# A change to a kernel

A Trainium2 kernel in Tile for eight cores. Each change is traced through the code before it is run; then its result is given, and at the end why.

## The inputs

From the reference program:

~~~python
kernel_name = 'mk_conv_preact_d2_conv_nhwc512_r4_dd1042'
_drawn_inputs = setup_float32
def setup_float32(seed: int=0):
    np.random.seed(seed)
    _w = jnp.asarray
    def _rec_inputs():
        import jax
        import jax.numpy as jnp
        _gk = jax.random.key(0)
        x = -0.0002091 + 1 * jax.random.normal(jax.random.fold_in(_gk, 1), (16, 28, 28, 128), jnp.float32)
        return x
    x = _rec_inputs()
    def _L0_conv_setup():
        import jax, jax.numpy as jnp
        import numpy as np
        from jax import lax
        NUM_GROUPS = 32
        key = jax.random.key(0)
        kx, kw = jax.random.split(key)
        B, H, Wd, Cin = (16, 28, 28, 128)
        filters = 128
        x = jax.random.normal(kx, (B, H, Wd, Cin), dtype=jnp.float32)
        W = jax.random.normal(kw, (3, 3, Cin // NUM_GROUPS, filters), dtype=jnp.float32) * 0.05
        return {'x': x, 'W': W}
    _L0_conv_all = _L0_conv_setup()
    _L0_conv_in = {k: v for k, v in _L0_conv_all.items() if k in ('W',)}
    del _L0_conv_all
    def _L1_conv_setup():
        import jax, jax.numpy as jnp
        import numpy as np
        DIM = 128
        HEADS = 16
        HEAD_DIM = DIM // HEADS
        K = 7
        R = (K - 1) // 2
        SCALE = HEAD_DIM ** (-0.5)
        key = jax.random.key(0)
        k0, k1, k2, k3 = jax.random.split(key, 4)
        x = jax.random.normal(k0, (8, 56, 56, DIM), jnp.float32)
        w_qkv = jax.random.normal(k1, (DIM, 3 * DIM), jnp.float32) * 0.02
        b_qkv = jnp.zeros((3 * DIM,), jnp.float32)
        rpb = jax.random.normal(k2, (HEADS, 2 * K - 1, 2 * K - 1), jnp.float32) * 0.02
        w_proj = jax.random.normal(k3, (DIM, DIM), jnp.float32) * 0.02
        b_proj = jnp.zeros((DIM,), jnp.float32)
        return {'x': x, 'w_qkv': w_qkv, 'b_qkv': b_qkv, 'rpb': rpb, 'w_proj': w_proj, 'b_proj': b_proj}
    _L1_conv_all = _L1_conv_setup()
    _L1_conv_in = {k: v for k, v in _L1_conv_all.items() if k in ('w_qkv', 'b_qkv', 'rpb', 'w_proj', 'b_proj')}
    del _L1_conv_all
    return {'x': x, 'L0_conv_W': _L0_conv_in['W'], 'L1_conv_w_qkv': _L1_conv_in['w_qkv'], 'L1_conv_b_qkv': _L1_conv_in['b_qkv'], 'L1_conv_rpb': _L1_conv_in['rpb'], 'L1_conv_w_proj': _L1_conv_in['w_proj'], 'L1_conv_b_proj': _L1_conv_in['b_proj']}
def setup_float32(seed=0):
    import zlib
    import numpy as np
    out = dict(_drawn_inputs(seed))
    spreads = {'L1_conv_b_qkv': (0.0, 0.416), 'L1_conv_b_proj': (0.0, 0.1)}
    factors = {'L1_conv_w_qkv': 8.0, 'L1_conv_rpb': 8.0, 'L1_conv_w_proj': 2.697}
    for name, (base, spread) in spreads.items():
        noise = np.random.default_rng([zlib.crc32(name.encode()), seed]).standard_normal(out[name].shape)
        drawn = base * np.exp(spread * noise) if base else spread * noise
        out[name] = jnp.asarray(drawn.astype(out[name].dtype))
    for name, factor in factors.items():
        out[name] = (out[name] * factor).astype(out[name].dtype)
    return out
def setup_inputs():
    return {k: jnp.asarray(v).astype(jnp.bfloat16) for k, v in setup_float32(0).items()}
~~~

## The kernel

This version passes the check below. Lines that stand in the diff are not repeated here, as marked.

~~~python
import numpy as np
import ml_dtypes
import concourse.bass as bass
import concourse.tile as tile
from concourse import mybir
from concourse.libnrt import (
    TRN2_NUM_CORES_PER_NODE,
    PhysicalAddress,
    get_dma_mask_from_physical,
    logical_to_physical_core_id,
)
BF = mybir.dt.bfloat16
F32 = mybir.dt.float32
ACT = mybir.ActivationFunctionType
OP = mybir.AluOpType
SCALE = 8.0 ** -0.5
IOFF = 44
IW = 188
NK = 121
BANDS = [(0, 8, 0, 0), (8, 4, 5, 1), (12, 4, 9, 1), (16, 4, 13, 1), (20, 8, 17, 2)]
NQ = [8, 4, 8]
SLOTS = [
    [(0, 0)],
    [(0, 1), (0, 2)],
    [(0, 4)],
    [(0, 3), (1, 0)],
    [(1, 1), (1, 2), (1, 3), (2, 1)],
    [(1, 4), (2, 0)],
    [(2, 2), (2, 3), (3, 1), (3, 2)],
    [(2, 4), (3, 0)],
    [(3, 4), (4, 1)],
    [(4, 0)],
    [(4, 2), (4, 3)],
    [(4, 4)],
    [(3, 3)],
]
BLOCKS = [(0, 8), (8, 13)]
PIECES = [(0, 448), (448, 336)]
def input_shard_spec():
    return {"x": (("core_a", "core_b", "hbm"), None, None, None)}
def _start(t, q):
    return max(0, q - 3) if t == 0 else (q if t == 1 else min(q, 4))
def _shift(t, q):
    return 6 - q if t == 0 else 3 - q
def _consts():
    c = np.zeros((128, 0), np.float32)
    where = {}
    def put(name, a):
        nonlocal c
        full = np.zeros((128, a.shape[1]), np.float32)
        full[: a.shape[0]] = a
        where[name] = (c.shape[1], a.shape[1])
        c = np.concatenate([c, full], axis=1)
# ... lines 54 to 68 stand in the diff
    for t in range(3):
        for q in range(NQ[t]):
            s = _start(t, q)
            cm[:, off] = (kc >= s) & (kc < s + 7)
            off += 1
    put("cm", cm)
    for lo in range(7):
        base = 0 if lo < 3 else (2 if lo < 5 else 4)
        m = np.zeros((99, IW))
        for r in range(99):
            dh = r // 11 + base
# ... lines 80 to 92 stand in the diff
        for d in range(8):
            sel[r, s, 32 * g + 8 * j + d] = 1
    put("sel", sel.reshape(128, 1024))
    return c.astype(ml_dtypes.bfloat16), where
def kernel(tc, ins, outs):
    nc = tc.nc
    x, W = ins["x"], ins["L0_conv_W"]
    wqkv, bqkv = ins["L1_conv_w_qkv"], ins["L1_conv_b_qkv"]
    rpb, wproj, bproj = ins["L1_conv_rpb"], ins["L1_conv_w_proj"], ins["L1_conv_b_proj"]
    out = outs[0]
    carr, where = _consts()
    cdram = nc.inline_tensor(carr, name="ctab")
    gdram = nc.inline_tensor(
        (np.equal.outer(np.arange(128) // 4, np.arange(128) // 4) * 0.25).astype(np.float32), name="gtab"
    )
# ... lines 108 to 198 stand in the diff
            q = nr * nq
            ps = psS.tile([128, 2, 512], F32, name="es", tag="S")
            for r in range(nr):
                dsh = _shift(rt, r)
                lo = _start(rt, r) + dsh
                k = 0 if lo < 3 else (1 if lo < 5 else 2)
                s = IOFF + 11 * (dsh - 2 * k)
                l = C(f"i{lo}", 99)[:, s : s + 121]
                for hh in range(2):
                    o = ps[0:NK, hh, 0 : 8 * q].rearrange("p (h q) -> p h q", q=q)[:, :, r * nq : r * nq + nq]
                    c0 = coff[t] + hh * 8 * nq
                    nc.tensor.matmul(o, l, tT[k][0:99, c0 : c0 + 8 * nq], start=True, stop=True)
            e = cp.tile([128, 16, q], BF, name=f"E{rt}{t}")
            nc.scalar.copy(e[0:NK].rearrange("p (a h) q -> p a (h q)", a=2), ps[0:NK, :, 0 : 8 * q])
            ET[rt, t] = e
        def gn(src, outs_, eps):
            st = wp.tile([128, 2, 6], F32, name="st")
            for h in range(2):
# ... lines 217 to 227 stand in the diff
            nc.vector.tensor_tensor(sq[:], gs[:, 0:1], gs[:, 0:1], OP.mult)
            ve = wp.tile([128, 1], F32, name="ve")
            nc.vector.scalar_tensor_tensor(ve[:], gs[:, 1:2], eps, sq[:], OP.add, OP.subtract)
            rs = wp.tile([128, 1], F32, name="rs")
            nc.gpsimd.tensor_tensor(rs[:], ve[:], mhalf[:], OP.pow)
            for dst, ln in outs_:
                nc.vector.tensor_scalar(dst, ln, gs[:, 0:1], rs[:], OP.subtract, OP.mult)
        xT, x1, xn2, kT, qb, at, xs = [], [], [], [], [], [], []
        for i in range(2):
            xT.append(cp.tile([128, 784], BF, name=f"xT{i}"))
            x1.append(cp.tile([128, 784], BF, name=f"x1{i}"))
            xn2.append(cp.tile([128, 28, 28], BF, name=f"xn2{i}"))
            kT.append(cp.tile([128, 5, 308], BF, name=f"kT{i}"))
            xs.append(cp.tile([128, 5, 28, 11], BF, name=f"xs{i}"))
            qb.append(cp.tile([128, 8, 28, 28], BF, name=f"qb{i}"))
            at.append(cp.tile([128, 28, 28], BF, name=f"at{i}"))
        def pre1(i):
            pt = psW.tile([128, 7, 112], BF, name="xtp", tag="w")
            for k in range(7):
# ... lines 247 to 280 stand in the diff
                nc.tensor.matmul(pq[:], wq[:, 0:128], xn2[i][:, sl, :], start=True, stop=True)
                nc.scalar.activation(
                    qT[:, 392 * h : 392 * h + 392],
                    pq[:].rearrange("c a b -> c (a b)"),
                    ACT.Identity,
                    bias=bqf[:, 0:1],
                    scale=SCALE,
                )
            for h in range(8):
# ... lines 290 to 298 stand in the diff
                    r, c = tiles[a + u]
                    kr, kc = BANDS[r][2], BANDS[c][2]
                    nc.tensor.matmul(
                        pv[0:NK, u, :],
                        xs[i][:, c].rearrange("c a b -> c (a b)")[:, 11 * kr : 11 * kr + NK],
                        wq[:, 256:384],
                        start=True,
                        stop=True,
                    )
                dst = bass.AP(
                    vm[i].tensor if hasattr(vm[i], "tensor") else vm[i][:].tensor,
                    vm[i][0:NK, a].offset,
                    [vm[i][0:NK].ap[0], [128, 4 * n], [40, 4], [1, 8]],
                )
                src = pv[0:NK, 0:n, :].rearrange("p t (g j d) -> p (t g) j d", j=4, d=8)
                nc.scalar.copy(dst, src)
        brow = cp.tile([1, 128], BF, name="brow")
        def make_brow():
# ... lines 317 to 393 stand in the diff
            nc.vector.tensor_copy(Rb[:], R[:])
            nq = 64 * (ns - 1) + (16 if ns < 8 else 64)
            Os = wp.tile([128, 512], BF, name="Os")
            nc.scalar.copy(Os[:, 0:nq], O[:, 0:nq])
            pr = psW.tile([128, 512], F32, name="pr", tag="w")
            for s in range(ns):
                nc.tensor.matmul(
                    pr[:, 64 * s : 64 * s + 64],
                    C("sel")[:, 128 * s : 128 * s + 128],
                    Rb[:],
                    start=True,
# ... lines 405 to 422 stand in the diff
            po = psW.tile([112, 4, 128], F32, name="po", tag="w")
            a2 = at[i][:].rearrange("c a b -> c (a b)")[:, t0 : t0 + n].rearrange("c (p k) -> c p k", k=k)
            x2 = x1[i][:, t0 : t0 + n].rearrange("c (p k) -> c p k", k=k)
            for u in range(k):
                nc.tensor.matmul(po[:, u, :], a2[:, :, u], wpj[:], start=True, stop=False)
                nc.tensor.matmul(po[:, u, :], x2[:, :, u], C("ident"), start=False, stop=False)
# ... lines 429 to 462 stand in the diff
                        sem = cc.sems[2 * i + b]
                        ov = out.rearrange("(r i) h w c -> i r (h w) c", i=2)[i][:, t0 : t0 + n, :].rearrange(
                            "r (p k) c -> p r (k c)", k=k
                        )
                        if rank:
                            dst_phys = logical_to_physical_core_id(
                                arm.logical - rank, arm.node_id_4, trn_type="TRN2"
                            )
                            pa = PhysicalAddress.from_phys(dst_phys)
                            mask = get_dma_mask_from_physical(arm.pa.phys, dst_phys)
                            cc.remote_dma(
                                land[:, rank, cs],
                                res[:, cs],
                                remote_sem=sem,
                                pid=pa.pnc,
                                routing_id=pa.rid,
                                dma_engine_mask=mask,
                            )
                        else:
                            inc = 0
                            for r in range(1, 8):
# ... lines 484 to 490 stand in the diff
~~~

## The check

Each version is built for the chip and then run in the instruction-level simulator with its race detector on. The run must end, and the outputs must be finite and agree with the reference within bounds. A version can fail by a data race, a semaphore race, a deadlock, NaN or inf, wrong values, a read of memory that it has not written, or a refusal by the build. The simulator fills memory that was never written with NaN and refuses most reads of bytes that still belong to an earlier tile. Tile gives a tile its slot at its first write; tiles of one tag take their slots in the order in which the code first writes them, while other ready work may be reordered; a deadlock over slots is found when the kernel is built.

## Change 1, to the kernel above

~~~diff
--- before.py
+++ after.py
@@ -54,15 +54,16 @@
     p = np.arange(128)
     put("ident", np.eye(128))
     put("blk", (p[:, None] // 4 == p[None, :] // 4).astype(np.float32))
+    put("rep", (np.arange(4)[:, None] == p[None, :] % 4).astype(np.float32))
     put("qm", ((p[:, None] // 8) % 8 == np.arange(8)[None, :]).astype(np.float32))
     put("one", np.ones((128, 128)))
-    z = np.zeros((128, 63))
-    z[:, 31] = 1
-    put("z", z)
-    zr = np.zeros((128, 4, 32))
-    for j in range(4):
-        zr[:, j, 16 + j :: 4] = 1
-    put("zr", zr.reshape(128, 128))
+    ts = np.zeros((117, 11, 99))
+    for sh in range(-4, 7):
+        for m in range(99):
+            b = m % 11 + sh
+            if 0 <= b < 13:
+                ts[m // 11 * 13 + b, sh + 4, m] = 1
+    put("ts", ts.reshape(117, 1089))
     cm = np.zeros((99, 20))
     kc = np.arange(99) % 11
     off = 0
@@ -80,13 +81,13 @@
             if lo <= dh <= lo + 6:
                 m[r, r + IOFF] = 1
         put(f"i{lo}", m)
-    ts = np.zeros((117, 11, 99))
-    for sh in range(-4, 7):
-        for m in range(99):
-            b = m % 11 + sh
-            if 0 <= b < 13:
-                ts[m // 11 * 13 + b, sh + 4, m] = 1
-    put("ts", ts.reshape(117, 1089))
+    z = np.zeros((128, 63))
+    z[:, 31] = 1
+    put("z", z)
+    zr = np.zeros((128, 4, 32))
+    for j in range(4):
+        zr[:, j, 16 + j :: 4] = 1
+    put("zr", zr.reshape(128, 128))
     sel = np.zeros((128, 8, 128))
     for r in range(128):
         g, s, j = r // 32, (r % 32) // 4, r % 4
@@ -108,91 +109,103 @@
     with (
         tc.tile_pool(name="const", bufs=1) as cp,
         tc.tile_pool(name="work", bufs=2) as wp,
-        tc.tile_pool(name="pp", bufs=3) as pp,
+        tc.tile_pool(name="pp", bufs=5) as pp,
         tc.tile_pool(name="psS", bufs=2, space=bass.MemoryType.PSUM) as psS,
         tc.tile_pool(name="psO", bufs=1, space=bass.MemoryType.PSUM) as psO,
         tc.tile_pool(name="psW", bufs=2, space=bass.MemoryType.PSUM) as psW,
     ):
         land = cp.tile([112, 8, 14 * 128], BF, name="land")
         res = cp.tile([112, 14 * 128], BF, name="res")
-        xt = []
-        for i in range(2):
-            t = cp.tile([112, 7, 128], BF, name=f"xt{i}")
-            nc.sync.dma_start(out=t[:], in_=x[i].rearrange("h w c -> (h w) c").rearrange("(p k) c -> p k c", k=7))
-            xt.append(t)
         nconst = carr.shape[1]
         ct = cp.tile([128, nconst], BF, name="ct")
         def C(name, rows=128):
             o, n = where[name]
             return ct[0:rows, o : o + n]
-        split = where["i0"][0]
-        nc.scalar.dma_start(out=ct[:, 0:split], in_=cdram[:, 0:split])
+        e1, e2 = where["ts"][0], where["i0"][0]
+        xt = []
+        for i in range(2):
+            xt.append(cp.tile([112, 7, 128], BF, name=f"xt{i}"))
         rp = cp.tile([16, 169], BF, name="rp")
-        nc.scalar.dma_start(out=rp[:], in_=rpb.rearrange("n a b -> n (a b)"))
         gm = cp.tile([128, 128], F32, name="gm")
-        nc.scalar.dma_start(out=gm[:], in_=gdram[:, :])
-        wc = cp.tile([128, 9, 128], BF, name="wc")
-        wsrc = W.rearrange("a b i o -> i (a b) o")
-        for g in range(32):
-            eng = nc.gpsimd if g % 2 else nc.sync
-            eng.dma_start(out=wc[4 * g : 4 * g + 4], in_=wsrc)
-        nc.scalar.dma_start(out=ct[:, split:], in_=cdram[:, split:])
+        w4 = cp.tile([4, 9, 128], BF, name="w4")
         wq = cp.tile([128, 384], BF, name="wq")
+        wpj = cp.tile([128, 128], BF, name="wpj")
+        bq = cp.tile([128, 3], BF, name="bq")
+        bp = cp.tile([1, 128], BF, name="bp")
+        def ldx(i):
+            nc.sync.dma_start(
+                out=xt[i][:], in_=x[i].rearrange("h w c -> (h w) c").rearrange("(p k) c -> p k c", k=7)
+            )
+        ldx(0)
+        nc.scalar.dma_start(out=ct[:, 0:e1], in_=cdram[:, 0:e1])
+        nc.gpsimd.dma_start(out=rp[:], in_=rpb.rearrange("n a b -> n (a b)"))
+        nc.scalar.dma_start(out=w4[:], in_=W.rearrange("a b i o -> i (a b) o"))
+        nc.sync.dma_start(out=gm[:], in_=gdram[:, :])
+        nc.sync.dma_start(out=ct[:, e1:e2], in_=cdram[:, e1:e2])
+        nc.scalar.dma_start(out=ct[:, e2:], in_=cdram[:, e2:])
+        ldx(1)
         nc.sync.dma_start(out=wq[:], in_=wqkv[:, :])
-        wpj = cp.tile([128, 128], BF, name="wpj")
+        nc.sync.dma_start(out=bq[:], in_=bqkv.rearrange("(a p) -> p a", p=128))
         nc.sync.dma_start(out=wpj[:], in_=wproj[:, :])
-        bq = cp.tile([128, 3], BF, name="bq")
-        nc.gpsimd.dma_start(out=bq[:], in_=bqkv.rearrange("(a p) -> p a", p=128))
-        bp = cp.tile([1, 128], BF, name="bp")
         nc.sync.dma_start(out=bp[:], in_=bproj.rearrange("(a p) -> a p", a=1))
-        vm = []
+        xnp, vm = [], []
         for i in range(2):
-            t = cp.tile([128, 25, 4, 4, 32], BF, name=f"vm{i}")
-            nc.gpsimd.memset(t[:].rearrange("p t g j c -> p (t g j c)").bitcast(mybir.dt.uint32), 0)
-            vm.append(t)
-        xnp = []
+            xnp.append(cp.tile([128, 30, 30], BF, name=f"xnp{i}"))
+            vm.append(cp.tile([128, 25, 4, 4, 32], BF, name=f"vm{i}"))
+        mhalf = cp.tile([128, 1], F32, name="mhalf")
+        nc.gpsimd.memset(mhalf[:], -0.5)
         for i in range(2):
-            t = cp.tile([128, 30, 30], BF, name=f"xnp{i}")
-            nc.gpsimd.memset(t[:].rearrange("p a b -> p (a b)").bitcast(mybir.dt.uint32), 0)
-            xnp.append(t)
-        mhalf = cp.tile([128, 1], F32, name="mhalf")
-        nc.vector.memset(mhalf[:], -0.5)
+            nc.gpsimd.memset(xnp[i][:].rearrange("p a b -> p (a b)").bitcast(mybir.dt.uint32), 0)
+        def zero_vm(i):
+            for r in range(5):
+                nc.gpsimd.memset(
+                    vm[i][:, 5 * r : 5 * r + 5].rearrange("p t g j c -> p (t g j c)").bitcast(mybir.dt.uint32), 0
+                )
         wd = cp.tile([128, 9, 128], BF, name="wd")
-        nc.vector.tensor_tensor(wd[:], wc[:], C("blk").unsqueeze(1).broadcast_to([128, 9, 128]), OP.mult)
+        def make_wd():
+            for a in range(3):
+                pw = psW.tile([128, 3, 128], F32, name="pw", tag="w")
+                nc.tensor.matmul(
+                    pw[:], C("rep", 4), w4[:, 3 * a : 3 * a + 3, :], start=True, stop=True
+                )
+                nc.vector.tensor_tensor(
+                    wd[:, 3 * a : 3 * a + 3, :], pw[:], C("blk").unsqueeze(1).broadcast_to([128, 3, 128]), OP.mult
+                )
         bqf = cp.tile([128, 3], F32, name="bqf")
-        nc.vector.tensor_scalar(bqf[:, 0:1], bq[:, 0:1], SCALE, None, OP.mult)
-        nc.vector.tensor_copy(bqf[:, 1:3], bq[:, 1:3])
-        rT = []
-        for k, b in enumerate((0, 2, 4)):
-            pt = psW.tile([128, 16], BF, name="rtp", tag="w")
-            nc.tensor.transpose(pt[0:117, :], rp[:, 13 * b : 13 * b + 117], C("ident", 16)[:, 0:16])
-            t = cp.tile([128, 16], BF, name=f"rT{k}")
-            nc.vector.tensor_copy(t[0:117, :], pt[0:117, :])
-            rT.append(t)
+        def make_bq():
+            nc.vector.tensor_scalar(bqf[:, 0:1], bq[:, 0:1], SCALE, None, OP.mult)
+            nc.vector.tensor_copy(bqf[:, 1:3], bq[:, 1:3])
+        rT, tT = [], []
         coff = [0, 8 * 16, 12 * 16]
         qoff = [0, 8, 12]
-        tT = []
-        for k in range(3):
-            pt = psW.tile([128, 320], F32, name="ttp", tag="w")
-            for t in range(3):
-                nq = NQ[t]
-                for q in range(nq):
-                    s = 99 * (4 + _shift(t, q))
-                    o = pt[0:99, coff[t] : coff[t] + 16 * nq].rearrange("p (n q) -> p n q", q=nq)[:, :, q]
-                    nc.tensor.matmul(o, C("ts", 117)[:, s : s + 99], rT[k][0:117, :], start=True, stop=True)
-            e = wp.tile([128, 320], BF, name="tte")
-            nc.scalar.activation(e[0:99, :], pt[0:99, :], ACT.Exp)
-            tt = cp.tile([128, 320], BF, name=f"tT{k}")
-            for t in range(3):
-                nq = NQ[t]
-                sl = slice(coff[t], coff[t] + 16 * nq)
-                nc.vector.tensor_tensor(
-                    tt[0:99, sl].rearrange("p (n q) -> p n q", q=nq),
-                    e[0:99, sl].rearrange("p (n q) -> p n q", q=nq),
-                    C("cm", 99)[:, qoff[t] : qoff[t] + nq].unsqueeze(1).broadcast_to([99, 16, nq]),
-                    OP.mult,
-                )
-            tT.append(tt)
+        def make_T():
+            for k, b in enumerate((0, 2, 4)):
+                pt = psW.tile([128, 16], BF, name="rtp", tag="w")
+                nc.tensor.transpose(pt[0:117, :], rp[:, 13 * b : 13 * b + 117], C("ident", 16)[:, 0:16])
+                t = cp.tile([128, 16], BF, name=f"rT{k}")
+                nc.vector.tensor_copy(t[0:117, :], pt[0:117, :])
+                rT.append(t)
+            for k in range(3):
+                pt = psW.tile([128, 320], F32, name="ttp", tag="w")
+                for t in range(3):
+                    nq = NQ[t]
+                    for q in range(nq):
+                        s = 99 * (4 + _shift(t, q))
+                        o = pt[0:99, coff[t] : coff[t] + 16 * nq].rearrange("p (n q) -> p n q", q=nq)[:, :, q]
+                        nc.tensor.matmul(o, C("ts", 117)[:, s : s + 99], rT[k][0:117, :], start=True, stop=True)
+                e = wp.tile([128, 320], BF, name="tte")
+                nc.scalar.activation(e[0:99, :], pt[0:99, :], ACT.Exp)
+                tt = cp.tile([128, 320], BF, name=f"tT{k}")
+                for t in range(3):
+                    nq = NQ[t]
+                    sl = slice(coff[t], coff[t] + 16 * nq)
+                    nc.vector.tensor_tensor(
+                        tt[0:99, sl].rearrange("p (n q) -> p n q", q=nq),
+                        e[0:99, sl].rearrange("p (n q) -> p n q", q=nq),
+                        C("cm", 99)[:, qoff[t] : qoff[t] + nq].unsqueeze(1).broadcast_to([99, 16, nq]),
+                        OP.mult,
+                    )
+                tT.append(tt)
         ET = {}
         def build_E(rt, t):
             nr, nq = NQ[rt], NQ[t]
@@ -217,11 +230,9 @@
                 nc.vector.bn_stats(st[:, h, :], src[:, 392 * h : 392 * h + 392])
             mv = wp.tile([128, 2], F32, name="mv")
             nc.vector.bn_aggr(mv[:], st[:].rearrange("p a b -> p (a b)"))
-            m2 = wp.tile([128, 2], F32, name="m2")
-            nc.vector.tensor_copy(m2[:, 0:1], mv[:, 0:1])
-            nc.vector.scalar_tensor_tensor(m2[:, 1:2], mv[:, 0:1], mv[:, 0:1], mv[:, 1:2], OP.mult, OP.add)
+            nc.vector.scalar_tensor_tensor(mv[:, 1:2], mv[:, 0:1], mv[:, 0:1], mv[:, 1:2], OP.mult, OP.add)
             pg = psW.tile([128, 2], F32, name="pg", tag="w")
-            nc.tensor.matmul(pg[:], gm[:], m2[:], start=True, stop=True)
+            nc.tensor.matmul(pg[:], gm[:], mv[:], start=True, stop=True)
             gs = wp.tile([128, 2], F32, name="gs")
             nc.vector.tensor_copy(gs[:], pg[:])
             sq = wp.tile([128, 1], F32, name="sq")
@@ -247,34 +258,40 @@
                 nc.tensor.transpose(pt[:, k, :], xt[i][:, k, :], C("ident", 112)[:, 0:112])
             nc.scalar.copy(xT[i][:].rearrange("c (p k) -> c k p", k=7), pt[:])
             gn(xT[i][:], [(xnp[i][:, 1:29, 1:29], xT[i][:].rearrange("c (h w) -> c h w", w=28))], 1e-5)
-        def conv(i):
-            for h in range(2):
-                pc = psW.tile([128, 14, 28], F32, name="pc", tag="w")
-                for t in range(9):
-                    kh, kw = divmod(t, 3)
-                    nc.tensor.matmul(
-                        pc[:],
-                        wd[:, t, :],
-                        xnp[i][:, 14 * h + kh : 14 * h + kh + 14, kw : kw + 28],
-                        start=(t == 0),
-                        stop=(t == 8),
-                    )
-                sl = slice(392 * h, 392 * h + 392)
-                nc.vector.tensor_tensor(x1[i][:, sl], pc[:].rearrange("c a b -> c (a b)"), xT[i][:, sl], OP.add)
+        def conv(i, h):
+            pc = psW.tile([128, 14, 28], F32, name="pc", tag="w")
+            for t in range(9):
+                kh, kw = divmod(t, 3)
+                nc.tensor.matmul(
+                    pc[:],
+                    wd[:, t, :],
+                    xnp[i][:, 14 * h + kh : 14 * h + kh + 14, kw : kw + 28],
+                    start=(t == 0),
+                    stop=(t == 8),
+                )
+            sl = slice(392 * h, 392 * h + 392)
+            nc.vector.tensor_tensor(x1[i][:, sl], pc[:].rearrange("c a b -> c (a b)"), xT[i][:, sl], OP.add)
+        def pre2(i):
             v = x1[i][:].rearrange("c (h w) -> c h w", w=28)
             gn(
                 x1[i][:],
                 [(xn2[i][:], v)] + [(xs[i][:, c], v[:, :, BANDS[c][2] : BANDS[c][2] + 11]) for c in range(5)],
                 1e-5,
             )
-        def qkv(i):
+        def kproj(i):
+            kf = wp.tile([128, 28, 28], BF, name="kf")
+            for h in range(2):
+                sl = slice(14 * h, 14 * h + 14)
+                pk = psW.tile([128, 14, 28], F32, name="pk", tag="w")
+                nc.tensor.matmul(pk[:], wq[:, 128:256], xn2[i][:, sl, :], start=True, stop=True)
+                nc.scalar.activation(kf[:, sl, :], pk[:], ACT.Identity, bias=bqf[:, 1:2])
+            for c in range(5):
+                k0 = BANDS[c][2]
+                nc.vector.tensor_copy(
+                    kT[i][:, c].rearrange("c (a b) -> c a b", b=11), kf[:, :, k0 : k0 + 11]
+                )
+        def qproj(i):
             qT = wp.tile([128, 784], BF, name="qT")
-            for c in range(5):
-                pk = psW.tile([128, 308], F32, name="pk", tag="w")
-                nc.tensor.matmul(
-                    pk[:], wq[:, 128:256], xs[i][:, c].rearrange("c a b -> c (a b)"), start=True, stop=True
-                )
-                nc.scalar.activation(kT[i][:, c], pk[:], ACT.Identity, bias=bqf[:, 1:2])
             for h in range(2):
                 sl = slice(14 * h, 14 * h + 14)
                 pq = psW.tile([128, 14, 28], F32, name="pq", tag="w")
@@ -290,9 +307,9 @@
                 nc.vector.tensor_scalar(
                     qb[i][:, h].rearrange("c a b -> c (a b)"), qT[:], C("qm")[:, h : h + 1], None, OP.mult
                 )
-        def vproj(i):
+        def vproj(i, groups=range(7)):
             tiles = [(r, c) for r in range(5) for c in range(5)]
-            for a in range(0, 25, 4):
+            for a in [4 * g for g in groups]:
                 n = min(4, 25 - a)
                 pv = psW.tile([128, 4, 128], F32, name="pv", tag="w")
                 for u in range(n):
@@ -317,77 +334,100 @@
             pb = psW.tile([1, 128], F32, name="pb", tag="w")
             nc.tensor.matmul(pb[:], bq[:, 2:3], wpj[:], start=True, stop=True)
             nc.vector.tensor_tensor(brow[:], pb[:], bp[:], OP.add)
-        def attend(i, b):
+        live = {}
+        def tiles_of(si):
+            off, res_ = 0, []
+            for r, c in SLOTS[si]:
+                q = BANDS[r][1] * BANDS[c][1]
+                res_.append((r, c, off, q))
+                off += q
+            return res_, off
+        def scores(i, si):
+            S = psS.tile([128, 2, 512], F32, name="S", tag="S")
+            P = pp.tile([128, 2, 512], BF, name="P")
+            info, width = tiles_of(si)
+            for r, c, off, q in info:
+                q0, nr, kr, _ = BANDS[r]
+                c0, ncl, _, _ = BANDS[c]
+                for hh in range(2):
+                    pr = slice(64 * hh, 64 * hh + 64)
+                    o = (
+                        S[0:NK, hh, :]
+                        .rearrange("p (h q) -> p h q", q=64)[:, :, off : off + q]
+                        .rearrange("p h (a b) -> p h a b", b=ncl)
+                    )
+                    nc.tensor.matmul(
+                        o,
+                        kT[i][pr, c, 11 * kr : 11 * kr + NK],
+                        qb[i][pr, :, q0 : q0 + nr, c0 : c0 + ncl],
+                        start=True,
+                        stop=True,
+                        tile_position=(64 * hh, 0),
+                    )
+            S3 = S[0:NK].rearrange("p a (h q) -> p (a h) q", q=64)[:, :, 0:width]
+            P3 = P[0:NK].rearrange("p a (h q) -> p (a h) q", q=64)
+            nc.scalar.activation(P3[:, :, 0:width], S3, ACT.Exp)
+            live[i, si] = P3
+            runs = []
+            for r, c, off, q in info:
+                ty = (BANDS[r][3], BANDS[c][3])
+                if runs and runs[-1][0] == ty:
+                    runs[-1][3] += 1
+                else:
+                    runs.append([ty, off, q, 1])
+            for ty, off, q, n in runs:
+                for eng, h0, h1 in ((nc.gpsimd, 0, 6), (nc.vector, 6, 16)):
+                    pv_ = P3[:, h0:h1, off : off + n * q].rearrange("p h (t q) -> p h t q", q=q)
+                    ev = ET[ty][0:NK, h0:h1].unsqueeze(2).broadcast_to([NK, h1 - h0, n, q])
+                    eng.tensor_tensor(pv_, pv_, ev, OP.mult)
+        def mix(i, si):
+            b = 0 if si < BLOCKS[0][1] else 1
             s0, s1 = BLOCKS[b]
             ns = s1 - s0
-            O = psO.tile([128, 512], F32, name="O", tag="O")
-            D = psO.tile([128, 64], F32, name="D", tag="D")
-            for si in range(s0, s1):
-                sl = SLOTS[si]
-                S = psS.tile([128, 2, 512], F32, name="S", tag="S")
-                P = pp.tile([128, 2, 512], BF, name="P")
-                info = []
-                off = 0
-                for r, c in sl:
-                    q0, nr, kr, rt = BANDS[r]
-                    c0, ncl, kc, cl = BANDS[c]
-                    q = nr * ncl
-                    info.append((r, c, off, q))
-                    for hh in range(2):
-                        pr = slice(64 * hh, 64 * hh + 64)
-                        o = (
-                            S[0:NK, hh, :]
-                            .rearrange("p (h q) -> p h q", q=64)[:, :, off : off + q]
-                            .rearrange("p h (a b) -> p h a b", b=ncl)
-                        )
-                        nc.tensor.matmul(
-                            o,
-                            kT[i][pr, c, 11 * kr : 11 * kr + NK],
-                            qb[i][pr, :, q0 : q0 + nr, c0 : c0 + ncl],
-                            start=True,
-                            stop=True,
-                            tile_position=(64 * hh, 0),
-                        )
-                    off += q
-                S3 = S[0:NK].rearrange("p a (h q) -> p (a h) q", q=64)[:, :, 0:off]
-                P3 = P[0:NK].rearrange("p a (h q) -> p (a h) q", q=64)
-                nc.scalar.activation(P3[:, :, 0:off], S3, ACT.Exp)
-                for r, c, o_, q in info:
-                    e = ET[BANDS[r][3], BANDS[c][3]]
-                    eng = nc.gpsimd if si % 3 == 2 else nc.vector
-                    eng.tensor_tensor(P3[:, :, o_ : o_ + q], P3[:, :, o_ : o_ + q], e[0:NK], OP.mult)
-                for r, c, o_, q in info:
-                    t = 5 * r + c
-                    for j in range(4):
-                        for g in range(4):
-                            n = 4 * g + j
-                            nc.tensor.matmul(
-                                O[32 * g : 32 * g + 32, 64 * (si - s0) + o_ : 64 * (si - s0) + o_ + q],
-                                vm[i][0:NK, t, g, j, :],
-                                P3[:, n, o_ : o_ + q],
-                                start=(j == 0),
-                                stop=(j == 3),
-                                tile_position=(0, 32 * g),
-                            )
-                last = si == s1 - 1
+            if si == s0:
+                live["O"] = psO.tile([128, 512], F32, name="O", tag="O")
+                live["D"] = psO.tile([128, 64], F32, name="D", tag="D")
+            O, D = live["O"], live["D"]
+            P3 = live[i, si]
+            info, width = tiles_of(si)
+            for r, c, o_, q in info:
+                t = 5 * r + c
                 for j in range(4):
                     for g in range(4):
                         n = 4 * g + j
-                        m = 4 * (si - s0) + j
-                        if ns < 8 and last:
-                            l = C("zr", NK)[:, 32 * j : 32 * j + 32]
-                            rhs = P3[:, n, 0:16].unsqueeze(1).broadcast_to([NK, 4, 16])
-                        else:
-                            l = C("z", NK)[:, 31 - m : 63 - m]
-                            rhs = P3[:, n, 0:64]
                         nc.tensor.matmul(
-                            D[32 * g : 32 * g + 32, :],
-                            l,
-                            rhs,
-                            start=(si == s0 and j == 0),
-                            stop=(last and j == 3),
+                            O[32 * g : 32 * g + 32, 64 * (si - s0) + o_ : 64 * (si - s0) + o_ + q],
+                            vm[i][0:NK, t, g, j, :],
+                            P3[:, n, o_ : o_ + q],
+                            start=(j == 0),
+                            stop=(j == 3),
                             tile_position=(0, 32 * g),
                         )
+            last = si == s1 - 1
+            for j in range(4):
+                for g in range(4):
+                    n = 4 * g + j
+                    m = 4 * (si - s0) + j
+                    if ns < 8 and last:
+                        l = C("zr", NK)[:, 32 * j : 32 * j + 32]
+                        rhs = P3[:, n, 0:16].unsqueeze(1).broadcast_to([NK, 4, 16])
+                    else:
+                        l = C("z", NK)[:, 31 - m : 63 - m]
+                        rhs = P3[:, n, 0:64]
+                    nc.tensor.matmul(
+                        D[32 * g : 32 * g + 32, :],
+                        l,
+                        rhs,
+                        start=(si == s0 and j == 0),
+                        stop=(last and j == 3),
+                        tile_position=(0, 32 * g),
+                    )
+            if last:
+                normalize(i, b)
+        def normalize(i, b):
+            s0, s1 = BLOCKS[b]
+            ns = s1 - s0
+            O, D = live["O"], live["D"]
             R = wp.tile([128, 64], F32, name="R")
             nc.vector.reciprocal(R[:], D[:])
             Rb = wp.tile([128, 64], BF, name="Rb")
@@ -405,18 +445,16 @@
                     stop=True,
                 )
             for si in range(s0, s1):
-                off = 64 * (si - s0)
-                for r, c in SLOTS[si]:
-                    q0, nr, kr, rt = BANDS[r]
-                    c0, ncl, kc, cl = BANDS[c]
-                    q = nr * ncl
+                for r, c, o_, q in tiles_of(si)[0]:
+                    off = 64 * (si - s0) + o_
+                    q0, nr, _, _ = BANDS[r]
+                    c0, ncl, _, _ = BANDS[c]
                     nc.vector.tensor_tensor(
                         at[i][:, q0 : q0 + nr, c0 : c0 + ncl],
                         Os[:, off : off + q].rearrange("p (a b) -> p a b", b=ncl),
                         pr[:, off : off + q].rearrange("p (a b) -> p a b", b=ncl),
                         OP.mult,
                     )
-                    off += q
         def project(i, b):
             t0, n = PIECES[b]
             k = n // 112
@@ -429,34 +467,42 @@
                 nc.tensor.matmul(po[:, u, :], C("one", 1)[:, 0:112], brow[:], start=False, stop=True)
             c0 = 128 * (7 * i + 4 * b)
             nc.scalar.copy(res[:, c0 : c0 + 128 * k], po[:, 0:k, :].rearrange("p k c -> p (k c)"))
+        zero_vm(0)
         pre1(0)
-        make_brow()
-        conv(0)
+        make_wd()
+        conv(0, 0)
+        conv(0, 1)
+        make_T()
+        make_bq()
+        pre2(0)
         for t in range(3):
             build_E(0, t)
-        qkv(0)
-        vproj(0)
+        kproj(0)
+        qproj(0)
+        vproj(0, range(0, 2))
         for t in range(3):
             build_E(1, t)
-        for t in range(3):
-            build_E(2, t)
-        pre1(1)
-        conv(1)
-        attend(0, 0)
-        qkv(1)
-        vproj(1)
-        project(0, 0)
-        attend(0, 1)
-        project(0, 1)
-        attend(1, 0)
-        project(1, 0)
-        attend(1, 1)
-        project(1, 1)
+        zero_vm(1)
+        todo = [
+            lambda: vproj(0, range(2, 4)),
+            lambda: vproj(0, range(4, 7)),
+            lambda: [build_E(2, t) for t in range(3)],
+            lambda: pre1(1),
+            lambda: conv(1, 0),
+            lambda: conv(1, 1),
+            lambda: pre2(1),
+            lambda: kproj(1),
+            lambda: qproj(1),
+            lambda: vproj(1, range(0, 2)),
+            lambda: vproj(1, range(2, 4)),
+            lambda: vproj(1, range(4, 7)),
+            make_brow,
+        ]
         with tc.collective(replica_groups=[list(range(8))], shared_outs=[land[:]], sems=4) as cc:
-            for arm in tc.SwitchCoreId([mybir.EngineType.Pool, mybir.EngineType.SP], n=TRN2_NUM_CORES_PER_NODE):
-                rank = arm.logical % 8
-                for i in range(2):
-                    for b in range(2):
+            def ship(pieces):
+                for arm in tc.SwitchCoreId([mybir.EngineType.Pool, mybir.EngineType.SP], n=TRN2_NUM_CORES_PER_NODE):
+                    rank = arm.logical % 8
+                    for i, b in pieces:
                         t0, n = PIECES[b]
                         k = n // 112
                         cs = slice(128 * (7 * i + 4 * b), 128 * (7 * i + 4 * b + k))
@@ -484,7 +530,22 @@
                                 sp = logical_to_physical_core_id(arm.logical + r, arm.node_id_4, trn_type="TRN2")
                                 inc += bin(get_dma_mask_from_physical(sp, arm.pa.phys)).count("1")
                             nc.sync.dma_start(out=ov[:, 0:1], in_=res[:, cs].unsqueeze(1))
-                            if i == 0 and b == 0:
+                            if (i, b) == (0, 0):
                                 cc.wait_entry_barrier(synchronizes=[land[:]])
                             cc.wait_inc(sem, inc, acquire=[land[:, :, cs]])
                             nc.sync.dma_start(out=ov[:, 1:8], in_=land[:, 1:8, cs])
+            seq = [(i, si) for i in range(2) for si in range(13)]
+            LAG = 2
+            for k in range(len(seq) + LAG):
+                if k < len(seq):
+                    scores(*seq[k])
+                if k >= LAG:
+                    i, si = seq[k - LAG]
+                    mix(i, si)
+                    if si == 7 or si == 12:
+                        project(i, si == 12)
+                if todo:
+                    todo.pop(0)()
+                if k == 19:
+                    ship([(0, 0), (0, 1)])
+            ship([(1, 0), (1, 1)])
~~~

### Trace

1. Hunks in order.
- Constants: `rep` (4x128) is added, `ts` moves before `cm`, `z` and `zr` move after the `i{lo}` tables.
- Setup: `pp` bufs go 3 to 5; `ct` loads in three DMAs; `w4` replaces `wc`; `make_wd` builds `wd` through `pw` (tag "w"); the `vm` memsets become `zero_vm`; `mhalf` moves to GpSimd; `make_bq` and `make_T` become functions.
- `gn`: `m2` goes, `mv[:, 1:2]` is updated in place.
- `conv(i, h)`, `pre2`, `kproj` (new `kf`), `qproj`.
- `vproj` takes groups.
- `attend` splits into `scores`, `mix`, `normalize`; the E multiply is split over GpSimd and Vector.
- `normalize` takes offsets from `tiles_of`.
- New program order with `todo`.
- The attention loop now sits inside `tc.collective`, with `ship` at k=19 and at the end.

2. Is `ct` covered? The ranges `0:e1`, `e1:e2`, `e2:` are contiguous. The order ident, blk, rep, qm, one, ts, cm, i0 gives e1 < e2. All lookups go by name through `where`, so the reordering moves nothing for readers.

3. Does `make_wd` equal the old product? `C("rep", 4)` is [4,128] with rep[i,p] = (i == p%4). The matmul gives `pw[p] = w4[p%4]`, which the 32 old DMAs wrote. Moving size is 3x128 = 384 columns, 1536 bytes, inside one bank. The multiply has one PSUM input, `pw`, and runs on Vector. bf16 values pass through fp32 exactly.

4. In-place `mv`: out and in1 are both `mv[:, 1:2]`, and in0 and the scalar are `mv[:, 0:1]`. Column 1 becomes mean² + var and column 0 keeps the mean, the content `m2` had.

5. `kproj`: `pk` holds 392 fp32. Both halves of `kf` are written before the copies. `kT[i][:, c]` viewed [28,11] takes `kf[:, :, k0:k0+11]`, with largest k0 = 17 ending at 28. This is the layout of `xs[i][:, c]`. `make_bq` precedes `kproj(0)`, so the bias is written first.

6. Space: `wc` (2304 B) goes and `w4` reserves the same. Two more `P` slots add 4 KiB, `kf` adds 2x1568 B, `rep` 256 B. Growth is about 7.3 KiB. The large tiles are `vm` 51,200, `land` 28,672, `qb` 25,088, ET 12,800, `kT` and `xs` 12,320, `P` 10,240 and `ct` about 8 KiB, well under 208 KiB. PSUM stays at psS 2x2, O, D and psW 2, eight banks.

7. Writers before readers in the new order. `todo[j]` is emitted at the end of trip k=j, after `scores(k)` and `mix(k-2)`.
- ET row type 2 is built at the end of k=2. The first slot with r=4 is slot 8, at k=8. Types 0 and 1 are built before the loop.
- `vm[0]` group g holds t = 4g..4g+3. Groups 0-1 (t 0-7) precede the loop, 2-3 (t 8-15) come at k=0, 4-6 at k=1. The first `mix` is at k=2.
- Image 1: `kproj(1)` at k=7, `qproj(1)` at k=8, `scores(1,0)` at k=13. `vproj(1)` ends at k=11, `mix(1,0)` is at k=15, and `zero_vm(1)` precedes the loop.
- `zero_vm` covers 5x5 = 25 tiles.

8. `brow`: `make_brow` was called straight after `pre1(0)`; it is now `todo[12]`, the thirteenth entry, emitted at the end of k=12. Its only printed writer is `nc.vector.tensor_tensor(brow[:], pb[:], bp[:], OP.add)`. When is it first read? `project` contains `nc.tensor.matmul(po[:, u, :], C("one", 1)[:, 0:112], brow[:], start=False, stop=True)`. The loop calls `project(i, si == 12)` when `si == 7`. `seq[7]` is (0,7), mixed at k = 7 + LAG = 9. At that point `todo` has popped entries 0-8, the last being `qproj(1)`. So `project(0, False)` reads `brow` three trips before the code writes it.

9. What follows from that order? Dependencies are traced in code order. The four matmuls at k=9 find no earlier write of `brow`, so there is nothing for them to wait on. The write at k=12 is traced as a write after those reads and is ordered behind them. On every schedule the matmuls read 256 bytes of partition 0 that this tile has not written. Tile gives a tile its slot at its first write, so the read precedes even that. No other line writes `brow`; the printed `make_brow` body is whole, and the name occurs once in `todo`. The later `project(0, True)` at k=14 reads it after the write.

10. Slots, tag "P": `scores(k)` writes one P and `mix` at k+2 is its last reader, so three are live against five slots. Tag "S" tiles are released by the Exp or the copy that follows each. O and D: block 0 is released in `normalize` at k=9, and block 1 is first written at k=10. Each tag "w" tile is consumed inside its own function. No slot cycle appears.

11. The run merging. Slot 4: types (1,1),(1,1),(1,1),(1,1), q=16, n=4, width 64. Slot 1: (0,1),(0,2) give type (0,1), q=32, n=2. Slot 6 is four of (1,1). Slot 3: (0,3) is type (0,1), (1,0) is type (1,0), two runs. ET[ty] is [128,16,q] with q = NQ product, which matches. GpSimd touches heads 0-5 and Vector heads 6-15 of `P`, both in SBUF and disjoint. Slot 12 has width 16 and `mix` reads only `0:16` there.

12. Do interleaved groups clear bits? O and D have their own banks. Each O group runs j=0..3 per quadrant before the next tile starts. D accumulates over several trips, and only D's matmuls touch its bank. The sums hold.

13. `project(i, si == 12)` passes a bool; `PIECES[True]` and `4 * True` behave as 1. `project(0, 0)` needs pixels 0-447, rows 0-15, bands r=0..2. Block 0 holds (0,0)-(0,4), (1,0)-(1,4), (2,0)-(2,4), so they are written.

14. The collective now encloses compute and two `SwitchCoreId` loops. `ship` at k=19 sends pieces written at k=9 and k=14; semaphores stay `2*i+b`, one per piece. The Trainium skill does not say whether a collective scope may hold ordinary engine work, so no finding rests here.

15. Weighing. One fault is certain on every schedule: the read of `brow` in `project(0, False)` at k=9, before `make_brow` at k=12. It would be met as a read of unwritten memory; if that read were let through, NaN would reach `res`, and a build refusal of a read without a writer is the lesser alternative. The collective scope is only a possible earlier refusal. The forecast is a failure on the unwritten read.

Verdict before the run: it reads memory that it has not written, or goes out of bounds (chance of passing: 3 in 100).

### Result

The version read memory that it had not written, or went out of bounds.

~~~text
concourse.bass_interp.WorkerFailure: Worker process crashed during simulation: 1 (exit code 1), 2 (exit code 1), 3 (exit code 1), 4 (exit code 1), 5 (exit code 1), 6 (exit code 1), 7 (exit code 1), 8 (exit code 1)
Worker 1 raised RuntimeError: Attempt to read data for sbuf tensor brow_160 (id: 39) accessed memory that's uninitialized
(The other workers' errors are in this exception's `raised`, and on stderr.)
~~~

## Trying a fix

Steps 8 and 9 found this: `brow_160` in the message from worker 1 is `brow`, read by `project(0, False)` at k=9 and written by `todo[12]` at k=12. The repair calls `make_brow` before the loop; the other `todo` entries keep their trips.

~~~diff
--- before.py
+++ after.py
@@ -484,4 +484,5 @@
             build_E(1, t)
         zero_vm(1)
+        make_brow()
         todo = [
             lambda: vproj(0, range(2, 4)),
@@ -497,5 +498,4 @@
             lambda: vproj(1, range(2, 4)),
             lambda: vproj(1, range(4, 7)),
-            make_brow,
         ]
         with tc.collective(replica_groups=[list(range(8))], shared_outs=[land[:]], sems=4) as cc:
~~~

With the call before the loop, `brow` has its writer ahead of all four `project` calls, and their matmuls wait for it. Its inputs `bq`, `wpj` and `bp` are loaded in the setup, and `pb` takes one "w" slot that the add releases, so no space is added. The remaining risk is a second fault that the crash hid: the two `ship` switches and the later slots of image 1 lie behind k=9 and have not been seen to finish. Chance of passing: 87 in 100.

The patched version passed the check.

The run confirms that `brow` was the fault that stopped the failing version and that both `ship` calls finish behind it; the patched version was not run on a chip. The patch cures the fault. It gives up only the deferral of `make_brow` into the loop. Another place would be right after `make_bq()`, also ahead of every `project`; no run tested any single hunk alone.

## Why change 1 failed

The deciding rule is that Tile draws dependencies in code order, so a read emitted before a tile's first write has no writer to wait for. The original kernel was protected by calling `make_brow()` after `pre1(0)`, ahead of every `project`. By the code, a chip would be harmed too (not run): pixels 0-447 of each core's image 0 would get leftover SBUF bytes as their bias.

The trace in hindsight. Steps 8 and 9 decided it, and their trip numbers recount.

The result settles step 15's lesser alternative: the build accepted a read without an earlier writer, and the simulator refused the read before any NaN was reported. Step 14's open doubt is settled for this check, since the patched version keeps the compute and both `ship` calls inside `tc.collective` and passes; that settles nothing about the chip.

To carry over. When setup calls are deferred into a list that a pipelined loop pops once per trip, compute for each entry the trip that emits its write and the trip that emits the first read of that tile, lag included. The write must come first in code order; the same holds for any other move of a write in the code.
